# A change to a kernel

A Trainium2 kernel in Tile. Each change is traced through the code before it is run; then its result is given, and at the end why.

## The inputs

The reference program's inputs, by name, type and shape:

~~~text
x: float32 [16, 1024, 256]
adj: int32 [1024, 1024]
L0_gnn_W: float32 [256, 256]
L0_gnn_a: float32 [128]
L1_gnn_W: float32 [256, 256]
L1_gnn_a: float32 [512, 1]
L2_gnn_W: float32 [256, 256]
L2_gnn_a: float32 [4, 128]
L3_gnn_W: float32 [256, 256]
L3_gnn_a: float32 [512, 1]
~~~

## The kernel

This version passes the check below.

~~~python
from contextlib import ExitStack
import concourse.bass as bass
import concourse.tile as tile
from concourse import mybir
from concourse._compat import with_exitstack
from concourse.masks import make_identity
F32 = mybir.dt.float32
BF16 = mybir.dt.bfloat16
I32 = mybir.dt.int32
U8 = mybir.dt.uint8
AF = mybir.ActivationFunctionType
ALU = mybir.AluOpType
AX = mybir.AxisListType
PSUM = bass.MemoryType.PSUM
P = 128
EPS = 1e-5
SHIFT = 60.0
STREAMS = 4
WBUFS = 18
FOUR = (-4, -3, -2, -1, 0, 0, 1, 1, 2, 2, 3, 3, 4, 4, 5, 5, 6, 7, 7, 10)
ONE = (2, 2, 4, 4, 5, 5, 6, 6, 7, 7, 6, 6, 7, 7, 8, 8, 8, 9, 9, 11)
SOON = (0, 0, 1, 2, 3, 3, 4, 4, 5, 5, 5, 5, 6, 6, 7, 7, 8, 9, 9, 11)
FIRST = (-2, -2, -1, -1, 0, 0, 0, 0, 1, 1, 1, 1, 2, 2, 2, 2, 3, 3, 3, 5)
LATE = (0, 0, 1, 1, 2, 2, 3, 3, 3, 3, 3, 3, 4, 4, 4, 4, 5, 6, 6, 8)
LAYERS = [
    (4, 0.2, 0, 0),
    (1, 0.2, 0, 0),
    (4, 0.2, 128, 1),
    (1, 0.01, 0, 1),
]
@with_exitstack
def kernel_body(ctx: ExitStack, tc: tile.TileContext, x, adj, ws, avs, out):
    nc = tc.nc
    B, N, F = x.shape
    C = N // P
    K = F // P
    HALF = C // 2
    const = ctx.enter_context(tc.tile_pool(name="const", bufs=1))
    ident = const.tile([P, P], F32, name="ident")
    make_identity(nc, ident)
    neghalf = const.tile([P, C], F32, name="neghalf")
    nc.gpsimd.memset(neghalf, -0.5)
    half1 = const.tile([P, 1], F32, name="half1")
    nc.gpsimd.memset(half1, 0.5)
    ones = const.tile([P, P], F32, name="ones")
    nc.gpsimd.memset(ones, 1.0)
    identb = const.tile([P, P], BF16, name="identb")
    masks = [const.tile([P, C, N], U8, name=f"mask{i}") for i in range(2)]
    wx = []
    for l, (H, _, _, _) in enumerate(LAYERS):
        wx.append(const.tile([P, K, F + 2 * H], F32, name=f"wx{l}"))
    nbias = [const.tile([P, 1], F32, name=f"nbias{l}") for l in range(len(LAYERS))]
    rbias = [const.tile([P, 1], F32, name=f"rbias{l}") for l in range(len(LAYERS))]
    cbias = [const.tile([P, 1], F32, name=f"cbias{l}") for l in range(len(LAYERS))]
    shift60 = const.tile([P, 1], F32, name="shift60")
    nc.gpsimd.memset(shift60, SHIFT)
    warm = const.tile([P, 1], F32, name="warm")
    xpool = ctx.enter_context(tc.tile_pool(name="xpool", bufs=STREAMS))
    prep = ctx.enter_context(tc.tile_pool(name="prep", bufs=2))
    small = ctx.enter_context(tc.tile_pool(name="small", bufs=4))
    work = ctx.enter_context(tc.tile_pool(name="work", bufs=2))
    ps_g = ctx.enter_context(tc.tile_pool(name="ps_g", bufs=2, space=PSUM))
    ps_acc = ctx.enter_context(tc.tile_pool(name="ps_acc", bufs=2, space=PSUM))
    dram = ctx.enter_context(tc.tile_pool(name="dram", bufs=4, space=bass.MemoryType.DRAM))
    ps_p = ctx.enter_context(tc.tile_pool(name="ps_p", bufs=2, space=PSUM))
    L = len(LAYERS)
    steps = order_of_steps(B, L)
    xs = {}
    state = [dict() for _ in steps]
    def heads_of(t, H):
        return t[..., 0:F + H].rearrange("p c (h d) -> p c h d", h=H)
    def load_weights(l, queue=nc.sync):
        H = LAYERS[l][0]
        for k in range(K):
            queue.dma_start(out=heads_of(wx[l], H)[:, k, :, 0:F // H],
                            in_=ws[l][k * P:(k + 1) * P, :].rearrange("p (h d) -> p h d", h=H))
    def weight_columns(l):
        H, slope, hs, _ = LAYERS[l]
        D = F // H
        st = {}
        def vectors(queue=nc.sync):
            st["a"] = prep.tile([P, HALF, H, D], F32, name="e")
            queue.dma_start(
                out=st["a"][0:1, 2:4],
                in_=bass.AP(tensor=avs[l].tensor, offset=avs[l].offset,
                            ap=[[0, 1], [D, 2], [hs, H], [1, D]]))
        def spread():
            pa = ps_p.tile([P, 2, H, D], F32, name="pp")
            nc.tensor.matmul(pa.rearrange("p t h d -> p (t h d)"), lhsT=ones[0:1, :],
                             rhs=st["a"][0:1, 2:4].rearrange("p t h d -> p (t h d)"),
                             start=True, stop=True)
            nc.scalar.activation(st["a"][:, 0:2], pa, AF.Copy)
        def columns():
            for k in range(K):
                for part in range(2):
                    prod = st["a"][:, 2 + part]
                    wk = heads_of(wx[l], H)[:, k]
                    nc.vector.tensor_mul(prod, wk[:, :, 0:D], st["a"][:, part])
                    nc.vector.tensor_reduce(
                        wk[:, :, D] if part else wx[l][:, k, F + H:F + 2 * H], prod, AX.X, ALU.add)
            st["sq"] = small.tile([P, K, H], F32, name="sq", bufs=1)
            wd = heads_of(wx[l], H)[:, :, :, D]
            nc.vector.tensor_tensor(st["sq"], wd, wd, op=ALU.mult)
        def bound():
            pn = ps_p.tile([P, H], F32, name="pp")
            for k in range(K):
                nc.tensor.matmul(pn, lhsT=ones, rhs=st["sq"][:, k, :], start=(k == 0),
                                 stop=(k == K - 1))
            top = small.tile([P, 1], F32, name="top", bufs=1)
            nc.vector.tensor_reduce(top, pn, AX.X, ALU.max)
            nc.gpsimd.tensor_tensor(top, top, half1, op=ALU.pow)
            nc.gpsimd.tensor_scalar(cbias[l], top, 16.01, None, op0=ALU.mult)
            nc.gpsimd.tensor_scalar(nbias[l], top, -16.01 * slope, None, op0=ALU.mult)
            nc.gpsimd.tensor_scalar(rbias[l], top, -16.01 * (1.0 - slope), SHIFT,
                                    op0=ALU.mult, op1=ALU.add)
        return vectors, spread, columns, bound
    pairs = {}
    def mask_rows(c):
        st = {}
        def fetch_rows():
            st["raw"] = work.tile([P, N], I32, name="w", bufs=WBUFS)
            nc.sync.dma_start(out=st["raw"], in_=adj.rearrange("(p c) j -> p c j", p=P)[:, c])
        def sign():
            st["sgn"] = work.tile([P, 2, N], BF16, name="w", bufs=WBUFS)
            nc.vector.tensor_scalar(st["sgn"][:, 0], st["raw"], -1.0, 1.0, op0=ALU.max,
                                    op1=ALU.min)
        def turn():
            if c < HALF:
                if c % 2 == 0:
                    pairs[c // 2] = ps_g.tile([P, 2, C, P], BF16, name="g")
                pm = pairs[c // 2][:, c % 2]
            else:
                pm = ps_acc.tile([P, C, P], BF16, name="acc")
            st["pm"] = pm
            sgn = st["sgn"][:, 0].rearrange("p (q c) -> p c q", c=C)
            for jc in range(C):
                nc.tensor.transpose(pm[:, jc, :], sgn[:, jc, :], identb)
        def positive():
            nc.vector.tensor_scalar(masks[0][:, :, c * P:(c + 1) * P], st["pm"], 0.0, None,
                                    op0=ALU.is_gt)
        def nonzero():
            nc.scalar.activation(masks[1][:, :, c * P:(c + 1) * P], st["pm"], AF.Square)
        return fetch_rows, sign, turn, positive, nonzero
    def load(b, parts=1):
        xs[b] = xpool.tile([P, C, F], F32, name="x")
        xb = x[b].rearrange("(p c) f -> p c f", p=P)
        for i in range(parts):
            q = slice(i * C // parts, (i + 1) * C // parts)
            nc.sync.dma_start(out=xs[b][:, q], in_=xb[:, q])
    def preparation(n):
        b, l = steps[n]
        H, slope, _, _ = LAYERS[l]
        D = F // H
        st = state[n]
        def stats(half):
            if half == 0:
                st["bn"] = small.tile([P, C, 6], F32, name="bn")
            bn = st["bn"]
            for c in range(half * HALF, (half + 1) * HALF):
                nc.vector.bn_stats(bn[:, c, :], xs[b][:, c, :])
            if n == 0:
                q = slice(half * HALF, (half + 1) * HALF)
                if half == 1:
                    combine_end(slice(0, HALF), nc.vector)
                combine(q, nc.vector)
                if half == 1:
                    combine_end(q, nc.vector)
            elif half == 1:
                combine(slice(0, C), nc.gpsimd)
                combine_end(slice(0, C), nc.gpsimd)
        def combine(q, engine):
            bn = st["bn"]
            m0, s0, m1, s1 = (bn[:, q, i] for i in (1, 2, 4, 5))
            if q.start == 0:
                st["rstd"] = small.tile([P, C], F32, name="rstd")
                st["shift"] = small.tile([P, C], F32, name="shift")
                st["dev"] = small.tile([P, C], F32, name="dev")
            rstd, shift, dev = (st[i][:, q] for i in ("rstd", "shift", "dev"))
            engine.tensor_tensor(dev, m0, m1, op=ALU.subtract)
            engine.tensor_tensor(dev, dev, dev, op=ALU.mult)
            engine.tensor_scalar(dev, dev, 0.25, EPS, op0=ALU.mult, op1=ALU.add)
            engine.tensor_tensor(rstd, s0, s1, op=ALU.add)
            engine.tensor_scalar(rstd, rstd, 1.0 / F, None, op0=ALU.mult)
            engine.tensor_tensor(rstd, rstd, dev, op=ALU.add)
            nc.gpsimd.tensor_tensor(rstd, rstd, neghalf[:, q], op=ALU.pow)
            engine.tensor_tensor(shift, m0, m1, op=ALU.add)
        def combine_end(q, engine):
            rstd, shift = (st[i][:, q] for i in ("rstd", "shift"))
            engine.tensor_tensor(shift, shift, rstd, op=ALU.mult)
            engine.tensor_scalar(shift, shift, -0.5, None, op0=ALU.mult)
        def normalise(half):
            xn = st["xn", half] = prep.tile([P, HALF, F], F32, name="xn")
            for q in range(HALF):
                c = half * HALF + q
                nc.scalar.activation(xn[:, q, :], xs[b][:, c, :], AF.Identity,
                                     bias=st["shift"][:, c:c + 1], scale=st["rstd"][:, c:c + 1])
        def transpose(half, k):
            if k == 0:
                st["hT", half] = prep.tile([P, K, HALF * P], F32, name="hT")
            pt = ps_p.tile([P, HALF, P], F32, name="pp")
            for q in range(HALF):
                nc.tensor.transpose(pt[:, q, :], st["xn", half][:, q, k * P:(k + 1) * P], ident)
            nc.scalar.activation(st["hT", half][:, k, :], pt.rearrange("p q i -> p (q i)"),
                                 AF.Relu)
        def project(c):
            if c == 0:
                st["whx"] = prep.tile([P, C, F + 2 * H], F32, name="whx", bufs=3)
                st["rcol"] = small.tile([P, C, H], F32, name="rcol")
            half, q = divmod(c, HALF)
            pw = ps_p.tile([P, F + 2 * H], F32, name="pp")
            for k in range(K):
                nc.tensor.matmul(pw, lhsT=st["hT", half][:, k, q * P:(q + 1) * P],
                                 rhs=wx[l][:, k, :], start=(k == 0), stop=(k == K - 1))
            nc.scalar.activation(st["whx"][:, c, :], pw, AF.Copy)
            if q < HALF - 1:
                return
            s = slice(half * HALF, (half + 1) * HALF)
            wh = heads_of(st["whx"], H)[:, s]
            nc.scalar.activation(st["rcol"][:, s], wh[:, :, :, D], AF.Exp, bias=rbias[l],
                                 scale=1.0 - slope)
            nc.scalar.activation(wh[:, :, :, D], wh[:, :, :, D], AF.Exp, bias=nbias[l],
                                 scale=slope)
            nc.gpsimd.tensor_tensor(wh[:, :, :, 0:D], wh[:, :, :, 0:D],
                                    wh[:, :, :, D:D + 1].to_broadcast([P, HALF, H, D]),
                                    op=ALU.mult)
        def factors():
            gcol = st["gcol"] = small.tile([P, C, H], F32, name="gcol")
            nc.scalar.activation(gcol, st["whx"][:, :, F + H:F + 2 * H], AF.Relu, bias=cbias[l])
            nc.scalar.activation(gcol, gcol, AF.Exp, bias=shift60, scale=-(1.0 - slope))
        def rows():
            pt = ps_p.tile([C * H, P], F32, name="pp")
            nc.tensor.transpose(pt, st["gcol"].rearrange("p c h -> p (c h)"), ident)
            gT = small.tile([C * H, P], F32, name="gT", bufs=2)
            nc.scalar.activation(gT, pt, AF.Copy)
            st["grow"] = dram.tile([H, C, P], F32, name="grow")
            nc.sync.dma_start(out=st["grow"].rearrange("h c i -> c h i"), in_=gT)
        out = [lambda: stats(0), lambda: stats(1), lambda: normalise(0), lambda: normalise(1)]
        for half in range(2):
            out += [lambda half=half, k=k: transpose(half, k) for k in range(K)]
            out += [lambda c=c: project(c) for c in range(half * HALF, (half + 1) * HALF)]
        out += [factors, rows, lambda: fetch_heads(n + 1), lambda: None]
        return [(at, piece) for at, piece in zip(agenda_of[n], out, strict=True)]
    def fetch(n, h):
        gs = state[n]["gs", h] = work.tile([P, N], F32, name="gs", bufs=2)
        nc.sync.dma_start(out=gs, in_=state[n]["grow"][h].rearrange("c i -> (c i)")
                          .partition_broadcast(P))
    def broadcast(n, h):
        g = state[n]["g", h] = ps_g.tile([P, N], F32, name="g")
        nc.scalar.activation(g, state[n]["gs", h], AF.Copy)
    def weights(n, h, jc):
        w = state[n]["w", h, jc] = work.tile([P, N], F32, name="w", bufs=WBUFS)
        nc.vector.scalar_tensor_tensor(w, state[n]["g", h], state[n]["rcol"][:, jc, h:h + 1],
                                       masks[LAYERS[steps[n][1]][3]][:, jc, :],
                                       op0=ALU.max, op1=ALU.mult)
    def aggregate(n, h, i0, per):
        H = LAYERS[steps[n][1]][0]
        D = F // H
        st = state[n]
        if h == 0 and i0 == 0:
            st["y"] = work.tile([P, C, H, D + 1], F32, name="y")
        acc = ps_acc.tile([P, per, D + 1], F32, name="acc")
        cols = P // 2 if H > 1 else P
        for q in range(per):
            for jc in range(C):
                for o in range((i0 + q) * P, (i0 + q + 1) * P, cols):
                    nc.tensor.matmul(acc[o % P:o % P + cols, q, :],
                                     lhsT=st["w", h, jc][:, o:o + cols],
                                     rhs=st["whx"][:, jc, h * (D + 1):(h + 1) * (D + 1)], start=(jc == 0),
                                     stop=(jc == C - 1))
        if n == len(steps) - 1:
            b = steps[n][0]
            y = st["y"][:, i0, 0, 0:D]
            r = small.tile([P, 1], F32, name="rlast")
            nc.vector.reciprocal(r, acc[:, 0, D:D + 1])
            nc.vector.tensor_scalar(y, acc[:, 0, 0:D], r, 0.0, op0=ALU.mult, op1=ALU.max)
            nc.vector.tensor_add(xs[b][:, i0, :], xs[b][:, i0, :], y)
            nc.sync.dma_start(out=out[b].rearrange("(p c) f -> p c f", p=P)[:, i0],
                              in_=xs[b][:, i0, :])
            return
        nc.scalar.activation(st["y"][:, i0:i0 + per, h, :], acc, AF.Copy)
    def finish(n):
        b, l = steps[n]
        H = LAYERS[l][0]
        D = F // H
        st = state[n]
        def views(half):
            s = slice(half * HALF, (half + 1) * HALF)
            return (xs[b][:, s, :].rearrange("p c (h d) -> p (c h) d", h=H),
                    st["y"][:, s, :, 0:D].rearrange("p c h d -> p (c h) d"),
                    st["r"][:, s, :].rearrange("p c h -> p (c h)"))
        def divide():
            st["r"] = small.tile([P, C, H], F32, name="r")
            nc.vector.reciprocal(st["r"], st["y"][:, :, :, D])
        def scaled(half):
            xh, yh, r = views(half)
            engine = nc.vector if H > 1 and half == 0 else nc.gpsimd
            engine.tensor_tensor(yh, yh, r[:, :, None].to_broadcast([P, HALF * H, D]),
                                 op=ALU.mult)
            if l < L - 1:
                e = st["e", half] = prep.tile([P, HALF * H, D], F32, name="e")
                nc.gpsimd.tensor_scalar(e, yh, 0.0, -3.0e38, op0=ALU.min, op1=ALU.max)
        def exponential(half):
            if l < L - 1:
                nc.scalar.activation(st["e", half], st["e", half], AF.Exp)
        def add(half):
            xh, yh, r = views(half)
            if l < L - 1:
                e = st["e", half]
                nc.vector.scalar_tensor_tensor(e, e, -1.0, yh, op0=ALU.add, op1=ALU.max)
                nc.gpsimd.tensor_add(xh, xh, e)
                return
            nc.vector.scalar_tensor_tensor(xh, yh, 0.0, xh, op0=ALU.max, op1=ALU.add)
        def store(half):
            nc.sync.dma_start(
                out=out[b].rearrange("(p c) f -> p c f", p=P)[:, half * HALF:(half + 1) * HALF],
                in_=xs[b][:, half * HALF:(half + 1) * HALF, :])
            if half == 1 and b + STREAMS < B:
                load(b + STREAMS)
        at = (0, 0, 0, 0, 1, 1, 1) if H > 1 else (0, 0, 1, 1, 2, 2, 3)
        return list(zip(at, (divide, lambda: scaled(0), lambda: exponential(0), lambda: scaled(1),
                             lambda: exponential(1), lambda: add(0), lambda: add(1)))) + (
                    [(4, lambda: store(0)), (4, lambda: store(1))] if l == L - 1 else [])
    def groups(n):
        if LAYERS[steps[n][1]][0] == 1:
            return [(0, i, 1) for i in range(C)]
        return [(h, i, HALF) for h in range(LAYERS[steps[n][1]][0]) for i in (0, HALF)]
    tiles = [(n, h, jc) for n, (b, l) in enumerate(steps) for h in range(LAYERS[l][0])
             for jc in range(C)]
    place = {t: i for i, t in enumerate(tiles)}
    done = {"tiles": 0, "g": 0, "gs": 0, "rows": 0, "free": 0, "prepared": 0}
    agenda = []
    def prepare(upto):
        while agenda and agenda[0][0] <= upto:
            _, n, piece, last = agenda.pop(0)
            piece()
            if last:
                done["prepared"] = n + 1
    def plan(n):
        new = preparation(n)
        agenda.extend((at, n, piece, i == len(new) - 1) for i, (at, piece) in enumerate(new))
        agenda.sort(key=lambda a: a[:2])
    def fetch_heads(below=0):
        done["rows"] = max(done["rows"], below)
        while done["gs"] < min(done["g"] + 2 * C, len(tiles)):
            n, h, _ = tiles[done["gs"]]
            if n >= done["rows"]:
                break
            fetch(n, h)
            done["gs"] += C
    def emit_tiles(upto, must=False):
        while done["tiles"] < min(upto, len(tiles)):
            i = done["tiles"]
            while done["g"] <= min(i + C // 2, len(tiles) - 1):
                n, h, _ = tiles[done["g"]]
                if n >= done["prepared"]:
                    if i < done["g"] or not must:
                        break
                    prepare(max(a[0] for a in agenda if a[1] == n))
                broadcast(n, h)
                done["g"] += C
                fetch_heads()
            if i >= done["g"]:
                return
            weights(*tiles[i])
            done["tiles"] += 1
    last, agenda_of = {}, []
    for n, (b, l) in enumerate(steps):
        free = 8 * (last[b % STREAMS] + 1) + (8 if l == 0 else 2) if b % STREAMS in last else -99
        last[b % STREAMS] = n
        start = 8 * (n - 2)
        kind = ONE if LAYERS[l][0] == 1 else SOON if n < 4 else FOUR
        if free > start + kind[0]:
            kind = LATE
            start = max(free, agenda_of[-1][0] + 5)
        agenda_of.append([start + k for k in kind] if n > 1 else FIRST)
        if n > 2:
            was = agenda_of[n - 1]
            assert agenda_of[n][2] >= was[4] and agenda_of[n][3] >= was[10]
    ending = []
    later = {}
    with tc.manual_schedule():
        blocks = [mask_rows(c) for c in range(C)]
        layer = [weight_columns(l) for l in range(L)]
        layer[0][0](nc.scalar)
        load(0, 2)
        load_weights(0)
        for c in range(C):
            blocks[c][0]()
        load(1)
        load_weights(1)
        nc.scalar.activation(warm, half1, AF.Exp)
        nc.vector.tensor_copy(identb, ident)
        layer[0][1]()
        first = [piece for _, piece in preparation(0)]
        def sign(c):
            if c < C:
                blocks[c][1]()
                blocks[c][2]()
            if c > 0:
                blocks[c - 1][3]()
        for i in (0, 1, 2, 3):
            first[i]()
        layer[0][2]()
        first[4]()
        first[5]()
        layer[0][3]()
        sign(0)
        for i, c in ((6, 1), (8, 2), (10, 3), (12, 4), (14, 5)):
            first[i]()
            first[i + 1]()
            sign(c)
        for piece in first[16:]:
            piece()
        for c in (4, 5, 0, 1, 2, 3):
            blocks[c][4]()
        sign(6)
        sign(7)
        sign(8)
        done["prepared"] = 1
        plan(1)
        planned = 2
        for _ in range(2):
            agenda.pop(0)[2]()
        emit_tiles(C, must=True)
        blocks[6][4]()
        blocks[7][4]()
        prepare(-1)
        for i in range(2, STREAMS):
            load_weights(i)
            load(i)
        for l, at in ((1, 1), (2, 8 * 3 + 3), (3, 8 * 5 + 3)):
            for i, piece in zip((0, 1, 2, 8), layer[l]):
                later[at + i] = piece
        for n in range(len(steps)):
            for k, (h, i0, per) in enumerate(groups(n)):
                while planned < len(steps) and agenda_of[planned][0] <= 8 * n + k:
                    plan(planned)
                    planned += 1
                emit_tiles(place[n, h, C - 1] + 1, must=True)
                aggregate(n, h, i0, per)
                if i0 + per == C:
                    done["free"] = place[n, h, C - 1] + 1
                while ending and ending[0][0] <= k:
                    ending.pop(0)[1]()
                if 8 * n + k in later:
                    later[8 * n + k]()
                prepare(8 * n + k)
                ahead = 6 if per > 1 else 3
                emit_tiles(min(done["tiles"] + ahead, done["free"] + WBUFS))
            for _, piece in ending:
                piece()
            ending = finish(n) if n < len(steps) - 1 else []
def order_of_steps(B, L):
    depth = B // STREAMS * L
    one = [[(k // L * STREAMS + s, k % L) for k in range(depth)] for s in range(STREAMS)]
    turns = [0, 1, 2, 0, 3, 1, 2] + [0, 3, 1, 0, 2, 1, 3, 2] * (depth // 2 - 2)
    turns += [0, 3, 1, 0, 2, 3, 1, 2, 3]
    return [one[s].pop(0) for s in turns]
_OUT = ((16, 1024, 256), "float32")
def kernel(**inputs):
    import numpy as np
    import concourse.bacc as bacc
    from concourse.bass_utils import run_bass_kernel_spmd
    nc = bacc.Bacc("TRN2", target_bir_lowering=False, num_devices=1)
    arrays, aps = {}, {}
    for name, a in inputs.items():
        a = np.ascontiguousarray(a)
        arrays[f"in_{name}"] = a
        aps[name] = nc.dram_tensor(f"in_{name}", a.shape, mybir.dt.from_np(a.dtype),
                                   kind="ExternalInput").ap()
    out = nc.dram_tensor("out_0", _OUT[0], mybir.dt.from_np(np.dtype(_OUT[1])),
                         kind="ExternalOutput").ap()
    with tile.TileContext(nc) as tc:
        kernel_body(tc, aps["x"], aps["adj"], [aps[f"L{l}_gnn_W"] for l in range(4)],
                         [aps[f"L{l}_gnn_a"] for l in range(4)], out)
    r = run_bass_kernel_spmd(nc, [arrays], core_ids=[0])
    return r.results[0]["out_0"]
~~~

## The check

Each version is built for the chip and then run in the instruction-level simulator with its race detector on. The run must end, and the outputs must be finite and agree with the reference within bounds. A version can fail by a data race, a semaphore race, a deadlock, NaN or inf, wrong values, a read of memory that it has not written, or a refusal by the build. The simulator fills memory that was never written with NaN and refuses most reads of bytes that still belong to an earlier tile. Tile gives a tile its slot at its first write; tiles of one tag take their slots in the order in which the code first writes them, while other ready work may be reordered; a deadlock over slots is found when the kernel is built.

## Change 1, to the kernel above

~~~diff
--- before.py
+++ after.py
@@ -17,11 +17,11 @@
 SHIFT = 60.0
 STREAMS = 4
 WBUFS = 18
-FOUR = (-4, -3, -2, -1, 0, 0, 1, 1, 2, 2, 3, 3, 4, 4, 5, 5, 6, 7, 7, 10)
-ONE = (2, 2, 4, 4, 5, 5, 6, 6, 7, 7, 6, 6, 7, 7, 8, 8, 8, 9, 9, 11)
-SOON = (0, 0, 1, 2, 3, 3, 4, 4, 5, 5, 5, 5, 6, 6, 7, 7, 8, 9, 9, 11)
-FIRST = (-2, -2, -1, -1, 0, 0, 0, 0, 1, 1, 1, 1, 2, 2, 2, 2, 3, 3, 3, 5)
-LATE = (0, 0, 1, 1, 2, 2, 3, 3, 3, 3, 3, 3, 4, 4, 4, 4, 5, 6, 6, 8)
+FOUR = (-8, -8, -5, -3, -2, -1, -1, 0, 0, 0, 0, 0, 0, 2, 2, 2, 2, 3, 8, 8, 10)
+ONE = (2, 2, 2, 4, 4, 5, 5, 6, 6, 6, 6, 6, 6, 8, 8, 8, 8, 8, 10, 10, 12)
+SOON = (0, 0, 0, 1, 2, 3, 3, 4, 4, 5, 5, 5, 5, 6, 6, 7, 7, 8, 9, 9, 11)
+FIRST = (-2, -2, -2, -1, -1, 0, 0, 0, 0, 1, 1, 1, 1, 2, 2, 2, 2, 3, 3, 3, 5)
+LATE = (0, 0, 0, 1, 1, 2, 2, 3, 3, 3, 3, 3, 3, 4, 4, 4, 4, 5, 6, 6, 8)
 LAYERS = [
     (4, 0.2, 0, 0),
     (1, 0.2, 0, 0),
@@ -165,7 +165,8 @@
                 combine(q, nc.vector)
                 if half == 1:
                     combine_end(q, nc.vector)
-            elif half == 1:
+        def combine_all():
+            if n > 0:
                 combine(slice(0, C), nc.gpsimd)
                 combine_end(slice(0, C), nc.gpsimd)
         def combine(q, engine):
@@ -234,7 +235,7 @@
             nc.scalar.activation(gT, pt, AF.Copy)
             st["grow"] = dram.tile([H, C, P], F32, name="grow")
             nc.sync.dma_start(out=st["grow"].rearrange("h c i -> c h i"), in_=gT)
-        out = [lambda: stats(0), lambda: stats(1), lambda: normalise(0), lambda: normalise(1)]
+        out = [lambda: stats(0), lambda: stats(1), combine_all, lambda: normalise(0), lambda: normalise(1)]
         for half in range(2):
             out += [lambda half=half, k=k: transpose(half, k) for k in range(K)]
             out += [lambda c=c: project(c) for c in range(half * HALF, (half + 1) * HALF)]
@@ -293,11 +294,13 @@
             nc.vector.reciprocal(st["r"], st["y"][:, :, :, D])
         def scaled(half):
             xh, yh, r = views(half)
-            engine = nc.vector if H > 1 and half == 0 else nc.gpsimd
-            engine.tensor_tensor(yh, yh, r[:, :, None].to_broadcast([P, HALF * H, D]),
-                                 op=ALU.mult)
+            rb = r[:, :, None].to_broadcast([P, HALF * H, D])
             if l < L - 1:
                 e = st["e", half] = prep.tile([P, HALF * H, D], F32, name="e")
+                if H > 1:
+                    nc.vector.scalar_tensor_tensor(e, yh, 0.0, rb, op0=ALU.min, op1=ALU.mult)
+            nc.gpsimd.tensor_tensor(yh, yh, rb, op=ALU.mult)
+            if l < L - 1 and H == 1:
                 nc.gpsimd.tensor_scalar(e, yh, 0.0, -3.0e38, op0=ALU.min, op1=ALU.max)
         def exponential(half):
             if l < L - 1:
@@ -317,7 +320,7 @@
             if half == 1 and b + STREAMS < B:
                 load(b + STREAMS)
         at = (0, 0, 0, 0, 1, 1, 1) if H > 1 else (0, 0, 1, 1, 2, 2, 3)
-        return list(zip(at, (divide, lambda: scaled(0), lambda: exponential(0), lambda: scaled(1),
+        return list(zip(at, (divide, lambda: scaled(0), lambda: scaled(1), lambda: exponential(0),
                              lambda: exponential(1), lambda: add(0), lambda: add(1)))) + (
                     [(4, lambda: store(0)), (4, lambda: store(1))] if l == L - 1 else [])
     def groups(n):
@@ -371,11 +374,12 @@
         kind = ONE if LAYERS[l][0] == 1 else SOON if n < 4 else FOUR
         if free > start + kind[0]:
             kind = LATE
-            start = max(free, agenda_of[-1][0] + 5)
+            start = max(free, agenda_of[-1][0] + 5, start - LATE[7])
         agenda_of.append([start + k for k in kind] if n > 1 else FIRST)
         if n > 2:
+            assert agenda_of[n][7] >= 8 * (n - 2)
             was = agenda_of[n - 1]
-            assert agenda_of[n][2] >= was[4] and agenda_of[n][3] >= was[10]
+            assert agenda_of[n][3] >= was[5] and agenda_of[n][4] >= was[11]
     ending = []
     later = {}
     with tc.manual_schedule():
@@ -398,18 +402,18 @@
                 blocks[c][2]()
             if c > 0:
                 blocks[c - 1][3]()
-        for i in (0, 1, 2, 3):
+        for i in (0, 1, 3, 4):
             first[i]()
         layer[0][2]()
-        first[4]()
         first[5]()
+        first[6]()
         layer[0][3]()
         sign(0)
-        for i, c in ((6, 1), (8, 2), (10, 3), (12, 4), (14, 5)):
+        for i, c in ((7, 1), (9, 2), (11, 3), (13, 4), (15, 5)):
             first[i]()
             first[i + 1]()
             sign(c)
-        for piece in first[16:]:
+        for piece in first[17:]:
             piece()
         for c in (4, 5, 0, 1, 2, 3):
             blocks[c][4]()
@@ -433,7 +437,8 @@
                 later[at + i] = piece
         for n in range(len(steps)):
             for k, (h, i0, per) in enumerate(groups(n)):
-                while planned < len(steps) and agenda_of[planned][0] <= 8 * n + k:
+                while planned < len(steps) and min(
+                        a[0] for a in agenda_of[planned:planned + 2]) <= 8 * n + k:
                     plan(planned)
                     planned += 1
                 emit_tiles(place[n, h, C - 1] + 1, must=True)
~~~

### Trace

1. Diff in order.
- Agendas: five tuples one entry longer, `FOUR` and `ONE` also re-timed.
- `stats`/`combine_all`: the gpsimd combine becomes its own piece (`rstd`, `shift`, `dev`, `bn`, 4 bufs each).
- `out`: the new piece sits at index 2.
- `scaled`: for H=4, `e` comes from a vector min-then-mult; `yh` is scaled on gpsimd.
- `finish`: scaled(1) now precedes exponential(0) (tag `e`, 2 bufs).
- Planner: LATE gains `start - LATE[7]`; one new assert, one with shifted indices.
- Prologue: indices into `first` shift.
- Planning loop: looks at two agendas.

2. Lengths, because `zip(..., strict=True)` refuses a mismatch. `out` has 5 + 2*(2+4) + 4 = 21 pieces. FOUR has 7 entries up to the second -1, six zeros, four 2s, then 3, 8, 8, 10: 21. ONE is 7+6+5+3 = 21. SOON, FIRST and LATE also count to 21. All are non-decreasing and the sort is stable, so each step keeps its piece order.

3. Index map: 0, 1 stats; 2 combine; 3, 4 normalise; 5, 6 transpose(0); 7-10 project 0-3; 11, 12 transpose(1); 13-16 project 4-7; 17 factors; 18 rows; 19 fetch; 20 end. The prologue runs 0, 1, 3, 4, then 5, 6, then pairs 7 to 16, then 17 on. Is skipped index 2 needed for n=0? `combine_all` does nothing when n is 0, and stats combines each half itself there. For n=1 two stats are popped; `prepare(-1)` runs combine at -2 and then both normalises at -1. Nothing reads `rstd` unwritten.

4. Step order. Streams: n=0..6 are 0,1,2,0,3,1,2; from 7 the cycle 0,3,1,0,2,1,3,2 runs six times to 54; 55..63 are 0,3,1,0,2,3,1,2,3. Layers: n=3,5,6 are layer 1; 7 layer 2; 8 layer 1; 9 layer 2; 10 layer 3; 11 layer 2. From there odd n have H=4 and even n H=1, up to 59. n=60 is layer 2; 61-63 are layer 3.

5. Do stats read `xs` before the stream's previous update is emitted? With s=8(n-2), FOUR starts at s-8.
- Distance 5, layer 2: free = s-14.
- Distance 5, layer 0: free = s-8, not greater, so FOUR stays. The previous finish, its stores and the new `load` come at k=4 of step n-4, before 8(n-3). Ordered.
- Distance 4 with H=4 (n=7, 9, 60): free = s-6 > s-8, so LATE.
- H=1 at distance 3: free = s+2 equals ONE's start. The H=4 add is at k=1 and `ending` runs before `prepare`.
- n=4 has stats at 8; xs[3] was loaded before the loop.
The reads follow the writes.

6. LATE starts. n=7: max(34, 34+5, 37) = 39. n=9: max(50, 50+5, 53) = 55. n=60: max(458, 448+5, 461) = 461. Entry 7 gives 42, 58 and 464 against 40, 56 and 464. The assert `agenda_of[n][7] >= 8 * (n - 2)` holds; FOUR gives s exactly, ONE s+6.

7. `xn` has 2 bufs, and under manual order it is enough that a slot's old readers are emitted before its new first write. Tightest is FOUR after ONE, with s the ONE step's base: normalise(0) at s+8-3 = s+5 against transposes 5, 6 at s+5; normalise(1) at s+6 against 11, 12 at s+6. Ties sort by n, so the older transposes go first. The asserts name only entries 5 and 11; are 6 and 12 later? In every tuple 5 equals 6 and 11 equals 12. n=4 after n=3: 13 >= 13 and 14 >= 14. n=7 after 6: 40 >= 37, 40 >= 38. n=9 after 8: 56 >= 53, 56 >= 54. n=60 after 59: 462 >= 455, 462 >= 456.

8. `hT` has 2 bufs and no assert. FOUR after ONE: first half written at s+7, old project(3) at s+6; second half at s+8, old project(7) at s+8, tie to the older step. n=7: 41 and 42 against 38 and 40. n=9: 57 and 58 against 54 and 56. n=2 after n=1: 3 and 5 against 1 and 2. No cycle forms.

9. `whx` has 3 bufs: project(0) of n takes the slot of n-3. At 8(n-2), all aggregates of n-3 are emitted (last at 8(n-3)+7), and `prepare` follows `aggregate` in the body. For n=3, project is at 14, after step 0's last aggregate at 7. `rcol`, `gcol`, `grow` and `bn` have 4 bufs with at most three or so steps alive. `pp` uses are contained in their pieces.

10. Planning loop: agenda_of[4][0] = 8 is below agenda_of[3][0] = 10. At time 8 the minimum over two plans 3 and then 4, before `prepare(8)`. Later pairs such as 66/64 for n=10/11 behave alike. Can `prepared` go backwards or a forced prepare run pieces early? Ends are 20 for n=3, 26 for n=4; 44, 47, 60, 63 for 6-9; 466, 469, 484 for 59-61. Each lies below 8n and they increase. Fetch entries increase too (42, 45 for 6, 7; 464, 467 for 59, 60), so `rows` never exposes an unwritten `grow`.

11. Layer constants: layer 1 columns at 3 and bound at 9, first project at 14. Layer 2: 29 and 35, first project at 42. Layer 3: 45 and 51, first project at 70. All written before being read.

12. Tag `e`, 2 bufs: scaled(0), scaled(1), exp(0), exp(1), add(0), add(1) hold exactly two tiles, and the next finish comes a step later. The `a` tiles share the tag: written at 1 (no ending yet), 27 (step 3, k=3, after the H=4 adds at k=1) and 43 (step 5, k=3, likewise). They are last read at 3, 29 and 45, before the next finish. No slot is wanted while a later piece still reads it. For H=1 the `at` values 0,0,1,1,2,2,3 stay sorted.

13. New arithmetic: e = min(y,0)*r, formerly min(y*r,0). r is the reciprocal of a sum of non-negative weights, so the sign is kept and the values match up to rounding. The -3e38 clamp is gone for H=4; an ordinary negative average passes through Exp as before. Shapes are [P, 16, 64] for `e`, `yh` and `rb`, all fp32 in SBUF from partition 0, so the Trainium skill's quadrant hazard for two SBUF inputs of a VectorE op does not apply. The vector op reads `yh`, then gpsimd overwrites it in place: a WAR across engines on tracked tiles, which Tile orders. `add` reads `yh` on vector after the gpsimd write, tracked too. For H=1, gpsimd scales `yh` and then takes the min, as before.

14. Weighing: the riskiest accesses are the exact ties in `xn` (s+5, s+6), `hT` (s+8) and `whx` (8(n-2)). They close through `agenda.sort(key=lambda a: a[:2])`, and through `aggregate` preceding `prepare`. No buffer grows. The forecast is that the version builds, ends and agrees with the reference.

Verdict before the run: it passes the check (chance of passing: 92 in 100).

### Result

The version passed the check. It also gave the right result on a Trainium2 chip.

## Why change 1 passed

A near version deadlocked:

~~~text
DeadlockException: Deadlock detected!
Tile whx_28542 (needed by I-28547, InstActivation from kernel.py::215) is waiting for a slot of tag 'whx' (without tag= or offset=, a tile's tag is its name) of pool 'prep' (bufs=3); all of that tag's slots are held by whx_27096, whx_27884, whx_28048.
Tile pp_28552 (needed by I-28553, InstMatmult from kernel.py::213) is waiting for a slot of tag 'pp' (without tag= or offset=, a tile's tag is its name) of pool 'ps_p' (bufs=2); all of that tag's slots are held by pp_28544, pp_28548.
If the tiles on a line above must be live at the same time, raise bufs= for their tag or give some of them another tag.
  line 476, in kernel: with tile.TileContext(nc) as tc:
~~~

From that version to this one:

~~~diff
--- before.py
+++ after.py
@@ -375,7 +375,8 @@
         if free > start + kind[0]:
             kind = LATE
-            start = max(free, agenda_of[-1][0] + 5)
+            start = max(free, agenda_of[-1][0] + 5, start - LATE[7])
         agenda_of.append([start + k for k in kind] if n > 1 else FIRST)
         if n > 2:
+            assert agenda_of[n][7] >= 8 * (n - 2)
             was = agenda_of[n - 1]
             assert agenda_of[n][3] >= was[5] and agenda_of[n][4] >= was[11]
@@ -437,5 +438,6 @@
         for n in range(len(steps)):
             for k, (h, i0, per) in enumerate(groups(n)):
-                while planned < len(steps) and agenda_of[planned][0] <= 8 * n + k:
+                while planned < len(steps) and min(
+                        a[0] for a in agenda_of[planned:planned + 2]) <= 8 * n + k:
                     plan(planned)
                     planned += 1
~~~

The weakest place is `whx`, with `bufs=3`: step n's `project(0)` takes the slot of step n-3. Its last reader, `aggregate`, is emitted at 8(n-3)+7, so entry 7 of the agenda must not precede that. This rule comes from the code; the message shows the penalty.

The early `FOUR` start of -8 makes `if free > start + kind[0]` true for three steps, n=7, 9 and 60. At n=60 (stream 3, last at 56) `free` is 458, above 464-8=456. In the near version `start = max(free, agenda_of[-1][0] + 5)` gives max(458, 453) = 458, so `project(0)` comes at 461. Step 57's aggregates run to 463.

The message fits: `whx_28542` waits while `whx_27096`, `whx_27884` and `whx_28048` hold the slots, likely steps 57, 58 and 59. The blocked `InstActivation` is likely the copy into `whx`. It is emitted ahead of step 57's last two aggregates, and `pp` fills behind it, so TensorE stops before those aggregates.

`start - LATE[7]` raises the start to 461 and entry 7 to 464; the new assert states the bound. At n=7 and n=9 the starts 39 and 55 are unchanged. In the earlier passing kernel `FOUR` began at -4, and 458 > 460 is false, so step 60 never used `LATE`.

The trace in hindsight. The forecast was right. Steps 5 and 6 decided it: step 5 found the three `LATE` steps, and step 6's "max(458, 448+5, 461) = 461" shows that only the third term moves step 60. Step 9 gave the reason, the reuse of a `whx` slot after step n-3's last aggregate.

Step 14 is false in "the riskiest accesses are the exact ties in ... `whx` (8(n-2))": the old slot's last read is emitted at 8(n-3)+7 = 8(n-2)-1, one trip earlier, so no tie exists there.

The pass settles the doubts over `xn`, `hT` and tag `e` for the build and the simulator. The right result on the chip adds one clean run.

To carry over. When a retimed agenda moves pieces earlier, recompute which steps switch to the fallback tuple, and for each compare the first write of every ring buffer with the last read of the step that owned its slot.
